# A change to a kernel

A Trainium2 kernel in raw Bass. Each change is traced through the code before it is run; then its result is given, and at the end why.

## The inputs

The reference program's inputs, by name, type and shape:

~~~text
L0_attn_seq: float32 [2, 1024, 128]
L0_attn_W_delta: float32 [128, 128]
L0_attn_b_delta: float32 [128]
L0_attn_W_value: float32 [128, 128]
L0_attn_b_value: float32 [128]
L0_ffn_weight: float32 [128, 128]
L0_ffn_alpha: float32 [1]
L0_ffn_bias: float32 [128]
L1_attn_W_Q: float32 [8, 128, 16]
L1_attn_W_K: float32 [8, 128, 16]
L1_attn_W_V: float32 [8, 128, 16]
L1_attn_W_G: float32 [128, 128]
L1_attn_W_O: float32 [128, 128]
L1_attn_gn_weight: float32 [128]
L1_attn_gn_bias: float32 [128]
L1_ffn_w_gate: float32 [128, 8]
L1_ffn_w_noise: float32 [128, 8]
L1_ffn_Wd: float32 [8, 128, 64]
L1_ffn_bd: float32 [8, 64]
L1_ffn_Wu: float32 [8, 64, 128]
L1_ffn_bu: float32 [8, 128]
~~~

## The kernel

This version passes the check below. Parts that the changes do not touch are left out, as marked.

~~~python
from contextlib import ExitStack
import numpy as np
import concourse.bass as bass
from concourse import mybir
F32 = mybir.dt.float32
F32R = mybir.dt.float32r
ALU = mybir.AluOpType
ACT = mybir.ActivationFunctionType
AX = mybir.AxisListType
P = 128
BATCH, SEQ, DIM = 2, 1024, 128
PAIRS = SEQ // P
HEADS, HEAD = 8, 16
CHUNK = 64
CHUNKS = P // CHUNK
STRIPES = 4
EXPERTS, NECK = 8, 64
DOWN = EXPERTS * NECK // P
EPS = 1e-5
LAG = 3
PEEL = 3
W_PARTS = [("delta", DIM), ("value", DIM), ("ffn", DIM), ("b_delta", 1), ("b_value", 1), ("b_ffn", 1),
           ("alpha", 1)]
V_PARTS = [("qk", 2 * DIM), ("v", DIM), ("g_logit", DIM + EXPERTS), ("o", DIM),
           ("down", EXPERTS * NECK), ("up", DOWN * DIM), ("b_down", DOWN), ("b_up", DIM),
           ("gn_w", DIM), ("gn_b", DIM)]
C_PARTS = [("identity", P), ("causal", CHUNK), ("same_head", DIM), ("even_head", 1), ("odd_head", 1),
           ("descending", BATCH * EXPERTS)]
def columns(parts):
    at, out = 0, {}
    for name, n in parts:
        out[name] = (at, at + n)
        at += n
    return out, at
W_AT, W_N = columns(W_PARTS)
V_AT, V_N = columns(V_PARTS)
C_AT, C_N = columns(C_PARTS)
def constants():
# ... lines 39 to 46 left out
    put("descending", np.tile(np.arange(EXPERTS, 0, -1), BATCH)[None, :])
# ... lines 48 to 61 left out
def two_layers(nc, x, w0, w1, const, tables, gate_rows, out):
    with ExitStack() as ctx:
        def sb(name, *shape):
            return ctx.enter_context(nc.sbuf_tensor(name, [P, *shape], F32))
        def sb_split(name, *shape):
            return [ctx.enter_context(nc.sbuf_tensor(name + part, [P, *shape], F32R)) for part in ("_high", "_low")]
        def sem(name):
            return ctx.enter_context(nc.semaphore(name))
# ... lines 70 to 76 left out
        W = {k: w0_sb[:, a:b] for k, (a, b) in W_AT.items()}
        V = {k: w1_sb[:, a:b] for k, (a, b) in V_AT.items()}
        C = {k: c_sb[:, a:b] for k, (a, b) in C_AT.items()}
# ... lines 80 to 146 left out
        state_b = sb("state_b", BATCH, DIM)
# ... lines 148 to 157 left out
        update = sb("update", BATCH, DIM)
        ps = ctx.enter_context(nc.psum_tensor("ps", [P, 8, 512], F32))
        bank_t = ps[:, 0, 0:256]
        bank_x = ps[:, 0, 256:512]
        bank_dv = ps[:, 1, :]
        bank_up = lambda p: bank_dv[:, 256:512] if isinstance(p, int) and p == PAIRS - 1 else bank_x
        bank_f = ps[:, 2, :]
        g_logits = bank_f[:, 0:BATCH * (DIM + EXPERTS)].rearrange("p (b n) -> p b n", b=BATCH)
# ... lines 166 to 171 left out
        names = """x_first x_next x_rest w0_in w1_in const_in tab_in ones_set zeros_set carry_set state_set v_split_set q_wide_set
# ... lines 173 to 178 left out
            gate_wide_in down_z0 down_z1 hidden_r0 hidden_r1 gated_h_r bias_z moe_z scores_z masked_r state_k0
            state_b_r state_k1 state_a_r y_z y_sq_r y_var_r y_vare_r y_rstd_r y_norm_r y_w_r
            gated_y_r gated_y_T gated_yT_r ret_z sig_moe_r moe_silu_r update_r out_r out_w""".split()
        S = {n: sem(n) for n in names}
        def live(p):
            return not isinstance(p, int) or 0 <= p < PAIRS
        def first(p):
            return isinstance(p, int) and p == 0
        def at_least(p, n):
            return not isinstance(p, int) or p >= n
        def through(p):
            return min(p + 1, PAIRS) if isinstance(p, int) else p + 1
        def all_steps(engine, step):
            for s in range(-1, PEEL):
                step(s)
            with engine.Fori(PEEL + 2, PAIRS + 1) as count:
                step(count - 2)
            for s in range(PAIRS - 1, PAIRS + LAG):
                step(s)
        def pair(buffer, b, p):
            return buffer[:, b, p, :] if isinstance(p, int) else buffer[:, b, bass.ds(p, 1), :]
        def both(buffer, p):
            return buffer[:, :, p, :] if isinstance(p, int) else buffer[:, :, bass.ds(p, 1), :]
        def spread(ap, n, m):
            return ap.rearrange("p (n o) -> p n o", o=1).to_broadcast([P, n, m])
        block = ctx.enter_context(nc.Block())
        @block.sync
        def _(sp):
# ... lines 207 to 215 left out
            def spread_gates(p):
                sp.wait_ge(S["gatesT_r"], p + 1)
                if not first(p):
                    sp.wait_ge(S["gate_wide_in"], p * 32)
                sp.dma_start(gate_rows, gatesT[0:EXPERTS, :]).then_inc(S["gate_rows_w"], 16)
                sp.wait_ge(S["gate_rows_w"], p * 16 + 16)
                if not first(p):
                    sp.wait_ge(S["gated_h_r"], p)
                rows = gate_rows.rearrange("(c h) t -> h c t", h=2)
                for h in range(2):
                    src = rows[h].rearrange("(o c) t -> o c t", o=1).to_broadcast([NECK, DOWN, BATCH * P])
                    sp.dma_start(gate_wide[NECK * h:NECK * (h + 1)], src).then_inc(S["gate_wide_in"], 16)
            def store(p):
                sp.wait_ge(S["out_r"], p + 1)
                o = out.rearrange("b (p t) d -> t b p d", t=P)
                for b in range(BATCH):
                    if isinstance(p, int):
                        dst = o[:, b, p, :]
                    else:
                        dst = o[:, b, bass.ds(p, 1), :]
                    sp.dma_start(dst, pair(out_sb, b, p)).then_inc(S["out_w"], 16)
            def step(s):
                if live(s - 2):
                    spread_gates(s - 2)
                if live(s - 3):
                    store(s - 3)
# ... lines 242 to 244 left out
        def _(pe):
            half = lambda b: slice(b * P, (b + 1) * P)
            def split_product(dst, left, right):
                pe.matmul(dst, left[0], right[1], start=True, stop=False)
                pe.matmul(dst, left[1], right[0], start=False, stop=False)
                return pe.matmul(dst, left[0], right[0], start=False, stop=True)
# ... lines 251 to 253 left out
            pe.wait_ge(S["const_in"], 16)
            def turn_y(p):
                pe.wait_ge(S["gated_y_r"], p + 1)
                if not (isinstance(p, int) and p == PAIRS - 1):
                    pe.wait_ge(S["moe_silu_r"], p + 1)
                for b in range(BATCH):
                    mm = pe.transpose(bank_t[:, half(b)], gated_y[:, b, :], C["identity"])
                mm.then_inc(S["gated_y_T"], 1)
            def turn_x(p):
                pe.wait_ge(S["xn0_r"], p + 1)
                if at_least(p, 2):
                    pe.wait_ge(S["xn1T_r"], p - 1)
                if at_least(p, 4):
                    pe.wait_ge(S["update_r"], p - 3)
                for b in range(BATCH):
                    mm = pe.transpose(bank_x[:, half(b)], xn0[:, b, :], C["identity"])
                mm.then_inc(S["xn0_T"], 1)
            def output(p):
                pe.wait_ge(S["gated_yT_r"], p + 1)
                for b in range(BATCH):
                    mm = pe.matmul(bank_t[:, half(b)], gated_yT[:, half(b)], V["o"], start=True, stop=True)
                mm.then_inc(S["ret_z"], 1)
            def project0(p):
                pe.wait_ge(S["xn0T_r"], p + 1)
                if first(p):
                    pe.wait_ge(S["w0_in"], 16)
                if not first(p):
                    pe.wait_ge(S["x1_r"], p)
                pe.matmul(bank_dv[:, 0:256], W["delta"], xn0T[:], start=True, stop=True)
                pe.matmul(bank_dv[:, 256:512], W["value"], xn0T[:], start=True, stop=True).then_inc(S["dv_z"], 1)
            def project_ffn(p):
                if first(p):
                    pe.wait_ge(S["tern_r"], 1)
                if at_least(p, 2):
                    pe.wait_ge(S["g_silu_r"], p - 1)
                    pe.wait_ge(S["logits_r"], p - 1)
                pe.matmul(bank_f[:, 0:256], w_tern[:], xn0T[:], start=True, stop=True).then_inc(S["ffn_z"], 1)
            def turn_gated0(p):
                pe.wait_ge(S["gated0_r"], p + 1)
                for b in range(BATCH):
                    mm = pe.transpose(bank_dv[:, half(b)], gated0[:, half(b)], C["identity"])
                mm.then_inc(S["gated0_T"], 1)
            def turn_x1(p):
                pe.wait_ge(S["xn1_r"], p + 1)
                pe.wait_ge(S["xn0T_r"], through(p + 1))
                if at_least(p, 3):
                    pe.wait_ge(S["update_r"], p - 2)
                for b in range(BATCH):
                    mm = pe.transpose(bank_t[:, half(b)], xn1[:, b, :], C["identity"])
                mm.then_inc(S["xn1_T"], 1)
            def project_qk(p):
                if first(p):
                    pe.wait_ge(S["w1_in"], 16)
                pe.wait_ge(S["xn1T_r"], p + 1)
                if not first(p):
                    pe.wait_ge(S["xn1T_low_r"], p)
                    pe.wait_ge(S["w1_high_r"], 3)
                    pe.wait_ge(S["w1_low_r"], 3)
                if not first(p):
                    pe.wait_ge(S["hidden_r1"], p)
                for b in range(BATCH):
                    dst = bank_qk[:, b * 256:b * 256 + 256]
                    if first(p):
                        mm = pe.matmul(dst, xn1T_first[:, half(b)], V["qk"], start=True, stop=True)
                    else:
                        mm = split_product(dst, [part[:, half(b)] for part in xn1T], [part[:] for part in w_qk])
                mm.then_inc(S["qk_z"], 1)
            def project_v(p):
                pe.wait_ge(S["xn1T_twice_r"], p + 1)
                if first(p):
                    pe.wait_ge(S["w_v_r"], 1)
                for b in range(BATCH):
                    for k in range(CHUNKS):
                        n = b * CHUNKS + k
                        mm = pe.matmul(bank_v[:, n * DIM:(n + 1) * DIM], xn1T_twice[:, n, :, :].rearrange("p h t -> p (h t)"),
                                       w_v[:], start=True, stop=True)
                mm.then_inc(S["v_z"], 1)
            def project_g(p):
                pe.wait_ge(S["ffn_silu_r"], through(p + 1))
                if not first(p):
                    pe.wait_ge(S["gatesT_r"], p)
                for b in range(BATCH):
                    if first(p):
                        mm = pe.matmul(g_logits[:, b, :], xn1T_first[:, half(b)], V["g_logit"],
                                       start=True, stop=True)
                    else:
                        mm = split_product(g_logits[:, b, :], [part[:, half(b)] for part in xn1T], [part[:] for part in w_g])
                mm.then_inc(S["g_z"], 1)
            def turn_qk(p):
                pe.wait_ge(S["qk_r"], p + 1)
                if not first(p):
                    pe.wait_ge(S["masked_r"], BATCH * p)
                for i in range(2):
                    for b in range(BATCH):
                        mm = pe.transpose(bank_qkT[:, (2 * i + b) * P:(2 * i + b + 1) * P], qk[:, b, i, :],
                                          C["identity"])
                mm.then_inc(S["qk_T"], 1)
            def experts_down(p):
                for c in range(DOWN):
                    if c == 2:
                        pe.wait_ge(S["v_split_r"], p + 1)
                    bank = (bank_qk, bank_v)[c // 2]
                    dst = bank[:, (c % 2) * 256:(c % 2) * 256 + 256]
                    if first(p):
                        mm = pe.matmul(dst, V["down"][:, c * P:(c + 1) * P], xn1T_first[:], start=True, stop=True)
                    else:
                        mm = split_product(dst, [part[:, c * P:(c + 1) * P] for part in w_down], [part[:] for part in xn1T])
                    if c % 2:
                        mm.then_inc(S[f"down_z{c // 2}"], 1)
            def turn_gates(p):
                pe.wait_ge(S["gates_r"], p + 1)
                pe.wait_ge(S["g_silu_r"], p + 1)
                pe.wait_ge(S["ffn_silu_r"], through(p + 2))
                for b in range(BATCH):
                    mm = pe.transpose(bank_f[0:EXPERTS, half(b)], gates[:, b, :], C["identity"])
                mm.then_inc(S["gates_T"], 1)
            def score(p, b):
                if b == 0:
                    pe.wait_ge(S["kT_r"], p + 1)
                    pe.wait_ge(S["q_wide_r"], p + 1)
                    pe.wait_ge(S["qT_r"], p + 1)
                elif not first(p):
                    pe.wait_ge(S["y_w_r"], p)
                for k in range(CHUNKS):
                    mm = pe.matmul(scores[:, b, k * 256:(k + 1) * 256], kT[:, b, k, :, :],
                                   q_wide[:, b, k, :, :].rearrange("p s i -> p (s i)"), start=True, stop=True)
                mm.then_inc(S["scores_z"], 1)
            def add_to_state(p, k):
                rows = slice(64 * k, 64 * k + 64)
                if k == 0:
                    pe.wait_ge(S["v_twice_r"], p + 1)
                    if first(p):
                        pe.wait_ge(S["state_set"], 1)
                        pe.wait_ge(S["zeros_set"], 1)
                        pe.matmul(bank_s, zeros[:, 0:P], zeros[:], start=True, stop=False, skip_group_check=True)
                    else:
                        pe.wait_ge(S["state_a_r"], p)
                else:
                    pe.wait_ge(S["state_b_r"], p + 1)
                for b in range(BATCH):
                    mm = pe.matmul(bank_s[:, b * DIM:(b + 1) * DIM], qk[rows, b, 1, :], v_twice[rows, b, k, :],
                                   start=False, stop=False, skip_group_check=True, tile_position=(64 * k, 0))
                mm.then_inc(S[f"state_k{k}"], 1)
            def read_out(p, k):
                if k == 0:
                    pe.wait_ge(S["masked_r"], BATCH * (p + 1))
                    pe.wait_ge(S["v_split_r"], p + 1)
                rows = slice(64 * k, 64 * k + 64)
                state = (state_a, state_b)[k]
                for b in range(BATCH):
                    at = b * P + k * CHUNK
                    pe.matmul(bank_y[rows, b * DIM:(b + 1) * DIM], qT[:, at:at + CHUNK], state[:, b, :],
                              start=True, stop=False, skip_group_check=True)
                    for i in range(STRIPES):
                        mm = pe.matmul(bank_y[rows, b * DIM + 32 * i:b * DIM + 32 * i + 32],
                                       masked[:, b, k, i, :], v_split[:, b, k, 32 * i:32 * i + 32],
                                       start=False, stop=(i == STRIPES - 1), skip_group_check=True)
                if k == CHUNKS - 1:
                    mm.then_inc(S["y_z"], 1)
            def experts_bias(p):
                pe.wait_ge(S["gatesT_r"], p + 1)
                pe.wait_ge(S["xn1T_r"], through(p + 2))
                pe.wait_ge(S["xn0T_r"], through(p + 3))
                if isinstance(p, int) and p > 0:
                    pe.wait_ge(S["update_r"], p)
                for b in range(BATCH):
                    mm = pe.matmul(bank_up(p)[:, half(b)], gatesT[0:EXPERTS, half(b)], V["b_up"][0:EXPERTS, :],
                                   start=(b == 0), stop=False, skip_group_check=True)
                mm.then_inc(S["bias_z"], 1)
            def experts_up(p):
                pe.wait_ge(S["gated_h_r"], p + 1)
                for b in range(BATCH):
                    for c in range(DOWN):
                        mm = pe.matmul(bank_up(p)[:, half(b)], gated_h[:, c, half(b)], V["up"][:, c * DIM:(c + 1) * DIM],
                                       start=False, stop=(c == DOWN - 1), skip_group_check=True)
                mm.then_inc(S["moe_z"], 1)
            def step(s):
                z, a, b, c, d = s + 1, s, s - 1, s - 2, s - 3
                if live(c):
                    score(c, 0)
                    score(c, 1)
                if live(d):
                    experts_bias(d)
                    if live(c) and not live(b):
                        turn_gates(c)
                    experts_up(d)
                    if not live(c):
                        turn_y(d)
                if live(c):
                    if live(b) or not live(d):
                        turn_gates(c)
                    add_to_state(c, 0)
                if live(b) and not live(c):
                    project_qk(b)
                    project_v(b)
                if live(z) and not live(b):
                    turn_x(z)
                if live(a):
                    turn_gated0(a)
                if live(c):
                    if live(b):
                        project_qk(b)
                    read_out(c, 0)
                    if live(d):
                        turn_y(d)
                    add_to_state(c, 1)
                    read_out(c, 1)
                if live(d):
                    output(d)
                if live(b):
                    if live(c):
                        project_v(b)
                    project_g(b)
                    if live(z):
                        turn_x(z)
                    turn_qk(b)
                    experts_down(b)
                if live(z):
                    project0(z)
                if live(a):
                    turn_x1(a)
                if live(z):
                    project_ffn(z)
            all_steps(pe, step)
        @block.scalar
        def _(act):
            act.dma_start(c_sb[:], const).then_inc(S["const_in"], 16)
            act.wait_ge(S["zeros_set"], 1)
            act.activation(table_load[:], zeros[:, 0:1], ACT.Sigmoid)
            def norm0_out(p):
                act.wait_ge(S["xn0_T"], p + 1)
                if not first(p):
                    act.wait_ge(S["ffn_z"], p)
                act.copy(xn0T[:], bank_x).then_inc(S["xn0T_r"], 1)
            def sigmoids0(p):
                if first(p):
                    act.wait_ge(S["w0_in"], 16)
                    act.wait_ge(S["neg_b_r"], 1)
                act.wait_ge(S["dv_z"], p + 1)
                if not first(p):
                    act.wait_ge(S["drive_r"], p)
                act.activation(delta[:], bank_dv[:, 0:256], ACT.Sigmoid, bias=W["b_delta"]).then_inc(S["delta_r"], 1)
                if not first(p):
                    act.wait_ge(S["scan_r"], 2 * p)
                act.activation(keep[:], bank_dv[:, 0:256], ACT.Sigmoid, bias=neg_b_delta[:], scale=-1.0).then_inc(S["keep_r"], 1)
                act.wait_ge(S["ffn_z"], p + 1)
                if not first(p):
                    act.wait_ge(S["ffn_silu_r"], p)
                act.activation(sig_ffn[:], bank_f[:, 0:256], ACT.Sigmoid, bias=W["b_ffn"]).then_inc(S["sig_ffn_r"], 1)
            def norm1_out(p):
                act.wait_ge(S["xn1_T"], p + 1)
                if not first(p):
                    act.wait_ge(S["down_z1"], p)
                chunks = bank_t.rearrange("p (n o t) -> p n o t", o=1, t=CHUNK).to_broadcast([P, BATCH * CHUNKS, 2, CHUNK])
                act.copy(xn1T_twice[:], chunks).then_inc(S["xn1T_twice_r"], 1)
                dst = xn1T_first if first(p) else xn1T[0]
                act.copy(dst[:], bank_t).then_inc(S["xn1T_r"], 1)
            def weights_high():
                act.wait_ge(S["w1_in"], 16)
                for name, w in (("qk", w_qk), ("g_logit", w_g), ("down", w_down)):
                    act.copy(w[0][:], V[name]).then_inc(S["w1_high_r"], 1)
            def v_out(p):
                act.wait_ge(S["v_z"], p + 1)
                if first(p):
                    act.wait_ge(S["v_split_set"], 1)
                else:
                    act.wait_ge(S["y_z"], p)
                act.copy(v_twice[:].rearrange("p b k d -> p (b k d)"), bank_v).then_inc(S["v_twice_r"], 1)
                for h in range(2):
                    rows = slice(64 * h, 64 * h + 64)
                    of_heads = lambda a: a.rearrange("p (s h d) -> p s h d", h=2, d=HEAD)[:, :, h, :]
                    ins = act.copy(of_heads(v_split[rows].rearrange("p b k d -> p (b k d)")), of_heads(bank_v[rows]))
                ins.then_inc(S["v_split_r"], 1)
            def gate_sigmoid(p):
                act.wait_ge(S["g_z"], p + 1)
                if not first(p):
                    act.wait_ge(S["g_silu_r"], p)
                act.activation(sig_g[:], g_logits[:, :, 0:DIM], ACT.Sigmoid).then_inc(S["sig_g_r"], 1)
            def shares(p):
                act.wait_ge(S["margin_r"], p + 1)
                if not first(p):
                    act.wait_ge(S["gates_r"], p)
                act.activation(share1[:], margin[:], ACT.Sigmoid).then_inc(S["share1_r"], 1)
                act.activation(share2[:], margin[:], ACT.Sigmoid, scale=-1.0).then_inc(S["share2_r"], 1)
            def qk_out(p):
                act.wait_ge(S["qk_T"], p + 1)
                if not first(p):
                    act.wait_ge(S["y_z"], p)
                keys = bank_qkT[:, 256:512].rearrange("p (b k j) -> p (b k) j", b=BATCH, k=CHUNKS)
                spots = kT[:].rearrange("p b k h j -> p (b k) h j")
                act.activation(spots[:, :, 0, :], keys, ACT.Copy, scale=C["even_head"])
                act.activation(spots[:, :, 1, :], keys, ACT.Copy, scale=C["odd_head"]).then_inc(S["kT_r"], 1)
                if first(p):
                    act.wait_ge(S["q_wide_set"], 1)
                for i in range(STRIPES):
                    rows = slice(32 * i, 32 * i + 32)
                    ins = act.copy(q_wide[rows, :, :, i, :].rearrange("p b k j -> p (b k) j"),
                                   bank_qkT[rows, 0:256].rearrange("p (n j) -> p n j", j=CHUNK))
                ins.then_inc(S["q_wide_r"], 1)
                act.copy(qT[:], bank_qkT[:, 0:256]).then_inc(S["qT_r"], 1)
            def gates_out(p):
                act.wait_ge(S["gates_T"], p + 1)
                if not first(p):
                    act.wait_ge(S["bias_z"], p)
                    act.wait_ge(S["gate_rows_w"], p * 16)
                act.copy(gatesT[0:EXPERTS, :], bank_f[0:EXPERTS, 0:256]).then_inc(S["gatesT_r"], 1)
            def experts_relu(p):
                for c in range(DOWN):
                    if c % 2 == 0:
                        act.wait_ge(S[f"down_z{c // 2}"], p + 1)
                    if c == 0 and not first(p):
                        act.wait_ge(S["gated_h_r"], p)
                    bank = (bank_qk, bank_v)[c // 2]
                    ins = act.activation(hidden[:, c, :], bank[:, (c % 2) * 256:(c % 2) * 256 + 256], ACT.Relu,
                                         bias=V["b_down"][:, c:c + 1])
                    if c % 2:
                        ins.then_inc(S[f"hidden_r{c // 2}"], 1)
            def y_out(p):
                act.wait_ge(S["gated_y_T"], p + 1)
                if isinstance(p, int):
                    if p > 0:
                        act.wait_ge(S["ret_z"], p)
                else:
                    act.wait_ge(S["moe_z"], p + 1)
                act.copy(gated_yT[:], bank_t).then_inc(S["gated_yT_r"], 1)
            def group_square(p):
                act.wait_ge(S["y_z"], p + 1)
                if not first(p):
                    act.wait_ge(S["y_var_r"], p)
                act.activation(y_sq[:].rearrange("p g d -> p (g d)"), bank_y, ACT.Square).then_inc(S["y_sq_r"], 1)
            def moe_sigmoid(p):
                act.wait_ge(S["moe_z"], p + 1)
                act.wait_ge(S["masked_r"], BATCH * (p + 1))
                act.activation(sig_moe[:], bank_up(p), ACT.Sigmoid, scale=0.5).then_inc(S["sig_moe_r"], 1)
            def step(s):
                z, a, b, c, d = s + 1, s, s - 1, s - 2, s - 3
                if live(b) and live(c):
                    norm1_out(b)
                if live(a):
                    sigmoids0(a)
                if live(b) and not live(c):
                    norm1_out(b)
                if live(c):
                    shares(c)
                    if live(b):
                        experts_relu(c)
                    gates_out(c)
                    if not live(b):
                        experts_relu(c)
                if live(d):
                    moe_sigmoid(d)
                    y_out(d)
                if live(c):
                    group_square(c)
                if live(b):
                    v_out(b)
                    gate_sigmoid(b)
                    if first(b):
                        weights_high()
                if live(z):
                    norm0_out(z)
                if live(b):
                    qk_out(b)
            all_steps(act, step)
        @block.vector
        def _(dve):
            dve.memset(ones[:], 1.0).then_inc(S["ones_set"], 1)
            dve.memset(carry[:], 0.0).then_inc(S["carry_set"], 1)
            def ternary_mean():
                dve.wait_ge(S["w0_in"], 16)
                dve.tensor_reduce(abs_sum[:], W["ffn"], AX.X, ALU.add, apply_absolute_value=True).then_inc(S["abs_sum_r"], 1)
                dve.tensor_scalar(neg_b_delta[:], W["b_delta"], -1.0, None, ALU.mult).then_inc(S["neg_b_r"], 1)
            def ternary_weights():
                dve.wait_ge(S["abs_total"], 1)
                dve.tensor_scalar(threshold[:, 0:1], bank_f[:, 0:1], 1.0 / (DIM * DIM), 0.7, ALU.mult, ALU.mult).then_inc(S["threshold_m"], 1)
                dve.wait_ge(S["threshold_m"], 1)
                dve.tensor_scalar(threshold[:, 1:2], threshold[:, 0:1], -1.0, None, ALU.mult).then_inc(S["threshold_r"], 1)
                dve.wait_ge(S["threshold_r"], 1)
                dve.tensor_scalar(above[:], W["ffn"], threshold[:, 0:1], None, ALU.is_gt).then_inc(S["above_r"], 1)
                dve.tensor_scalar(below[:], W["ffn"], threshold[:, 1:2], None, ALU.is_lt).then_inc(S["below_r"], 1)
                dve.wait_ge(S["above_r"], 1)
                dve.wait_ge(S["below_r"], 1)
                dve.tensor_tensor(above[:], above[:], below[:], ALU.subtract).then_inc(S["tern_sign"], 1)
                dve.wait_ge(S["tern_sign"], 1)
                dve.tensor_scalar(w_tern[:], above[:], W["alpha"], None, ALU.mult).then_inc(S["tern_r"], 1)
            def centre_values():
                dve.wait_ge(S["w1_in"], 16)
                dve.tensor_reduce(v_sum[:], V["v"].rearrange("p (h d) -> p h d", d=HEAD), AX.X, ALU.add).then_inc(S["v_sum_r"], 1)
                dve.wait_ge(S["v_sum_r"], 1)
                dve.scalar_tensor_tensor(w_v[:].rearrange("p (h d) -> p h d", d=HEAD), spread(v_sum[:], HEADS, HEAD), -1.0 / HEAD,
                                         V["v"].rearrange("p (h d) -> p h d", d=HEAD), ALU.mult, ALU.add).then_inc(S["w_v_r"], 1)
            def normalise(p, buffer, moments, rstd, xn, n):
                dve.wait_ge(S[f"rstd{n}_r"], p + 1)
                dve.wait_ge(S[f"moments{n}_r"], p + 1)
                for b in range(BATCH):
                    ins = dve.tensor_scalar(xn[:, b, :], pair(buffer, b, p), moments[:, b, 0:1], rstd[:, b:b + 1],
                                            ALU.subtract, ALU.mult)
                ins.then_inc(S[f"xn{n}_r"], 1)
            def norm0_stats(p, b):
                dve.wait_ge(S["x_first"], 16)
                if b == 0 and not first(p):
                    near = isinstance(p, int) and p < 3
                    dve.wait_ge(S["x_next" if near else "x_rest"], 16 * BATCH)
                ins = dve.bn_stats(stats0[:, b, :], pair(x_sb, b, p))
                if b == BATCH - 1:
                    ins.then_inc(S["stats0_r"], 1)
            def norm0_moments(p):
                dve.wait_ge(S["x_first"], 16)
                dve.wait_ge(S["stats0_r"], p + 1)
                if not first(p):
                    dve.wait_ge(S["xn0_r"], p)
                for b in range(BATCH):
                    ins = dve.bn_aggr(moments0[:, b, :], stats0[:, b, :])
                ins.then_inc(S["moments0_r"], 1)
            def norm0(p):
                if not first(p):
                    dve.wait_ge(S["xn0_T"], p)
                normalise(p, x_sb, moments0, rstd0, xn0, 0)
            def driven(p):
                dve.wait_ge(S["delta_r"], p + 1)
                dve.wait_ge(S["keep_r"], p + 1)
                if not first(p):
                    dve.wait_ge(S["scan_r"], 2 * p)
                dve.scalar_tensor_tensor(drive[:], bank_dv[:, 256:512], W["b_value"], delta[:], ALU.add,
                                         ALU.mult).then_inc(S["drive_r"], 1)
            def recurrence(p, b):
                dve.wait_ge(S["drive_r"], p + 1)
                if first(p):
                    dve.wait_ge(S["carry_set"], 1)
                elif b == 0:
                    dve.wait_ge(S["carry_r"], p)
                    dve.wait_ge(S["gated0_r"], p)
                at = slice(b * P, (b + 1) * P)
                dve.tensor_tensor_scan(scan[:, b, :], keep[:, at], drive[:, at], carry[:, b:b + 1],
                                       ALU.mult, ALU.add).then_inc(S["scan_r"], 1)
            def silu0(p):
                dve.wait_ge(S["sig_ffn_r"], p + 1)
                if not first(p):
                    dve.wait_ge(S["gated0_r"], p)
                dve.scalar_tensor_tensor(ffn_silu[:], bank_f[:, 0:256], W["b_ffn"], sig_ffn[:], ALU.add,
                                         ALU.mult).then_inc(S["ffn_silu_r"], 1)
            def carry_over(p):
                dve.wait_ge(S["scan_r"], p * 2 + 2)
                dve.tensor_copy(carry[:], scan[:, :, P - 1]).then_inc(S["carry_r"], 1)
            def residual0(p):
                dve.wait_ge(S["gated0_T"], p + 1)
                dve.tensor_tensor(both(x1_sb, p), bank_dv[:, 0:256].rearrange("p (b d) -> p b d", b=BATCH), both(x_sb, p),
                                  ALU.add).then_inc(S["x1_r"], 1)
            def norm1_stats(p):
                dve.wait_ge(S["x_first"], 16)
                dve.wait_ge(S["x1_r"], p + 1)
                for b in range(BATCH):
                    ins = dve.bn_stats(stats1[:, b, :], pair(x1_sb, b, p))
                ins.then_inc(S["stats1_r"], 1)
            def norm1_moments(p):
                dve.wait_ge(S["x_first"], 16)
                dve.wait_ge(S["stats1_r"], p + 1)
                if not first(p):
                    dve.wait_ge(S["xn1_r"], p)
                for b in range(BATCH):
                    ins = dve.bn_aggr(moments1[:, b, :], stats1[:, b, :])
                ins.then_inc(S["moments1_r"], 1)
            def norm1(p):
                if not first(p):
                    dve.wait_ge(S["xn1_T"], p)
                normalise(p, x1_sb, moments1, rstd1, xn1, 1)
            def rotate(p):
# ... lines 721 to 725 left out
                for i, dst in enumerate((by_cos, by_sin)):
                    t = tab[:, p, i, :] if isinstance(p, int) else tab[:, bass.ds(p, 1), i, :].rearrange("p o d -> p (o d)")
                    for b in range(BATCH):
                        ins = dve.tensor_tensor(dst[:, b, :].rearrange("p (c t) -> p c t", t=2),
# ... lines 730 to 732 left out
            def gate_silu(p):
                dve.wait_ge(S["sig_g_r"], p + 1)
                if not first(p):
                    dve.wait_ge(S["g_b_r"], p)
                dve.tensor_tensor(g_silu[:], g_logits[:, :, 0:DIM], sig_g[:], ALU.mult).then_inc(S["g_silu_r"], 1)
            def logits_out(p):
                dve.wait_ge(S["sig_g_r"], p + 1)
                dve.tensor_copy(logits[:], g_logits[:, :, DIM:]).then_inc(S["logits_r"], 1)
            def largest(p, n):
                dve.wait_ge(S[("logits_r", "rest_r")[n - 1]], p + 1)
                values, top = ((logits, top1), (rest, top2))[n - 1]
                dve.tensor_reduce(top[:], values[:], AX.X, ALU.max).then_inc(S[f"top{n}_r"], 1)
            def where_largest(p, n):
                values, top = ((logits, top1), (rest, top2))[n - 1]
                dve.wait_ge(S[f"top{n}_r"], p + 1)
                dve.tensor_tensor(is_top[:], values[:], spread(top[:], BATCH, EXPERTS), ALU.is_equal).then_inc(S[f"istop{n}_r"], 1)
            def order_keys(p, n):
                dve.wait_ge(S[f"istop{n}_r"], p + 1)
                dve.tensor_tensor(is_top[:], is_top[:], C["descending"].rearrange("p (b e) -> p b e", b=BATCH),
                                  ALU.mult).then_inc(S[f"firstkey{n}_r"], 1)
            def first_key(p, n):
                dve.wait_ge(S[f"firstkey{n}_r"], p + 1)
                dve.tensor_reduce(first_at[:], is_top[:], AX.X, ALU.max).then_inc(S[f"first{n}_r"], 1)
            def one_hot(p, n):
                dve.wait_ge(S[f"first{n}_r"], p + 1)
                hot = (hot1, hot2)[n - 1]
                if n == 1 and not first(p):
                    dve.wait_ge(S["gates_r"], p)
                dve.tensor_tensor(hot[:], is_top[:], spread(first_at[:], BATCH, EXPERTS), ALU.is_equal).then_inc(S[f"hot{n}_r"], 1)
            def without_first(p):
                dve.wait_ge(S["hot1_r"], p + 1)
                dve.scalar_tensor_tensor(rest[:], hot1[:], -3.0e38, logits[:], ALU.mult, ALU.add).then_inc(S["rest_r"], 1)
            def lead(p):
                dve.wait_ge(S["top2_r"], p + 1)
                dve.tensor_tensor(margin[:], top1[:], top2[:], ALU.subtract).then_inc(S["margin_r"], 1)
            def weigh(p):
                dve.wait_ge(S["share1_r"], p + 1)
                dve.wait_ge(S["share2_r"], p + 1)
                dve.wait_ge(S["hot2_r"], p + 1)
                dve.tensor_tensor(hot1[:], hot1[:], spread(share1[:], BATCH, EXPERTS), ALU.mult).then_inc(S["part1_r"], 1)
                dve.tensor_tensor(hot2[:], hot2[:], spread(share2[:], BATCH, EXPERTS), ALU.mult).then_inc(S["part2_r"], 1)
                dve.wait_ge(S["part1_r"], p + 1)
                dve.wait_ge(S["part2_r"], p + 1)
                if not first(p):
                    dve.wait_ge(S["gates_T"], p)
                dve.tensor_tensor(gates[:], hot1[:], hot2[:], ALU.add).then_inc(S["gates_r"], 1)
            def gate_hidden(p):
                dve.wait_ge(S["hidden_r1"], p + 1)
                dve.wait_ge(S["gate_wide_in"], p * 32 + 32)
                if not first(p):
                    dve.wait_ge(S["moe_z"], p)
                dve.tensor_tensor(gated_h[:], hidden[:], gate_wide[:], ALU.mult).then_inc(S["gated_h_r"], 1)
            def mask_scores(p, b):
                if first(p):
                    dve.wait_ge(S["const_in"], 16)
                dve.wait_ge(S["scores_z"], BATCH * p + b + 1)
                if b == 0 and not first(p):
                    dve.wait_ge(S["y_z"], p)
                causal = C["causal"].rearrange("p (o i) -> p o i", o=1).to_broadcast([P, CHUNKS * STRIPES, CHUNK])
                dve.tensor_tensor(masked[:, b].rearrange("p k s i -> p (k s) i"),
                                  scores[:, b, :].rearrange("p (n i) -> p n i", i=CHUNK), causal,
                                  ALU.mult).then_inc(S["masked_r"], 1)
            def state_out(p, k):
                dve.wait_ge(S[f"state_k{k}"], p + 1)
                dst, done = ((state_b, "state_b_r"), (state_a, "state_a_r"))[k]
                if k == 0 and not first(p):
                    dve.wait_ge(S["y_z"], p)
                same = C["same_head"].rearrange("p (o d) -> p o d", o=1).to_broadcast([P, BATCH, DIM])
                dve.tensor_tensor(dst[:], bank_s.rearrange("p (b d) -> p b d", b=BATCH), same, ALU.mult).then_inc(S[done], 1)
            def group_weigh(p):
                dve.wait_ge(S["g_w_r"], p + 1)
                dve.wait_ge(S["y_sq_r"], p + 1)
                if not first(p):
                    dve.wait_ge(S["y_norm_r"], p)
                dve.tensor_tensor(y_w[:].rearrange("p g d -> p (g d)"), bank_y, g_w[:].rearrange("p b d -> p (b d)"),
                                  ALU.mult).then_inc(S["y_w_r"], 1)
            def group_variance(p):
                dve.wait_ge(S["y_sq_r"], p + 1)
                if not first(p):
                    dve.wait_ge(S["y_vare_r"], p)
                dve.tensor_reduce(y_var[:], y_sq[:], AX.X, ALU.add).then_inc(S["y_var_r"], 1)
            def moe_out(p):
                dve.wait_ge(S["sig_moe_r"], p + 1)
                dve.wait_ge(S["y_rstd_r"], p + 1)
                dve.scalar_tensor_tensor(moe_silu[:], bank_up(p), 0.5, sig_moe[:], ALU.mult,
                                         ALU.mult).then_inc(S["moe_silu_r"], 1)
            def combine(p):
                dve.wait_ge(S["ret_z"], p + 1)
                dve.wait_ge(S["moe_silu_r"], p + 1)
                dve.wait_ge(S["y_rstd_r"], p + 1)
                dve.tensor_tensor(update[:].rearrange("p b d -> p (b d)"), bank_t, moe_silu[:],
                                  ALU.mult).then_inc(S["update_r"], 1)
            def step(s):
                z, a, b, c, d = s + 1, s, s - 1, s - 2, s - 3
                if live(c):
                    largest(c, 1)
                if live(z):
                    norm0_stats(z, 0)
                if live(c):
                    where_largest(c, 1)
                if live(z):
                    norm0_stats(z, 1)
                if live(c):
                    order_keys(c, 1)
                if live(z):
                    norm0_moments(z)
                    if first(z):
                        ternary_mean()
                    if not live(c):
                        norm0(z)
                    if first(z):
                        ternary_weights()
                if live(c):
                    first_key(c, 1)
                    one_hot(c, 1)
                    without_first(c)
                    largest(c, 2)
                    where_largest(c, 2)
                    lead(c)
                if live(a):
                    driven(a)
                if live(c):
                    order_keys(c, 2)
                if live(a):
                    recurrence(a, 0)
                if live(c):
                    first_key(c, 2)
                if live(a):
                    recurrence(a, 1)
                if live(c):
                    one_hot(c, 2)
                if live(a):
                    silu0(a)
                if live(c):
                    weigh(c)
                    mask_scores(c, 0)
                    mask_scores(c, 1)
                if live(a):
                    carry_over(a)
                if live(z):
                    if live(c):
                        norm0(z)
                if live(d):
                    moe_out(d)
                if live(c):
                    state_out(c, 0)
                if live(b):
                    if not live(c):
                        rotate(b)
                if live(a):
                    residual0(a)
                if live(b):
                    if live(c):
                        rotate(b)
                if live(a):
                    norm1_stats(a)
                    norm1_moments(a)
                if live(c):
                    state_out(c, 1)
                if live(d):
                    combine(d)
                if live(c):
                    group_weigh(c)
                    group_variance(c)
                if live(a):
                    norm1(a)
                    if first(a):
                        centre_values()
                if live(b):
                    gate_silu(b)
                    logits_out(b)
                if live(c):
                    gate_hidden(c)
            all_steps(dve, step)
        @block.gpsimd
        def _(pool):
            pool.memset(zeros[:], 0.0).then_inc(S["zeros_set"], 1)
            pool.memset(state_a[:], 0.0).then_inc(S["state_set"], 1)
            pool.memset(v_split[:], 0.0).then_inc(S["v_split_set"], 1)
            pool.memset(q_wide[:], 0.0).then_inc(S["q_wide_set"], 1)
            pool.memset(neg_half[:], -0.5).then_inc(S["neg_half_set"], 1)
            def inverse_root(p, moments, var, rstd, n):
                pool.wait_ge(S["neg_half_set"], 1)
                pool.wait_ge(S[f"moments{n}_r"], p + 1)
                pool.tensor_scalar(var[:], moments[:, :, 1], EPS, 1.0, ALU.add, ALU.mult).then_inc(S[f"var{n}_r"], 1)
                pool.wait_ge(S[f"var{n}_r"], p + 1)
                if not first(p):
                    pool.wait_ge(S[f"xn{n}_r"], p)
                pool.tensor_tensor(rstd[:], var[:], neg_half[:, 0:BATCH], ALU.pow).then_inc(S[f"rstd{n}_r"], 1)
            def weights_low():
                pool.wait_ge(S["w1_in"], 16)
                for i, (name, w) in enumerate((("qk", w_qk), ("g_logit", w_g), ("down", w_down))):
                    pool.wait_ge(S["w1_high_r"], i + 1)
                    pool.tensor_tensor(w[1][:], V[name], w[0][:].bitcast(F32), ALU.subtract).then_inc(S["w1_low_r"], 1)
            def norm1_low(p):
                pool.wait_ge(S["xn1T_r"], p + 1)
                pool.wait_ge(S["down_z1"], p)
                pool.tensor_tensor(xn1T[1][:].rearrange("p (n t) -> p n t", t=CHUNK), xn1T_twice[:, :, 0, :],
                                   xn1T[0][:].bitcast(F32).rearrange("p (n t) -> p n t", t=CHUNK),
                                   ALU.subtract).then_inc(S["xn1T_low_r"], 1)
            def gate0(p):
                pool.wait_ge(S["scan_r"], p * 2 + 2)
                pool.wait_ge(S["ffn_silu_r"], p + 1)
                if not first(p):
                    pool.wait_ge(S["gated0_T"], p)
                pool.tensor_tensor(gated0[:], scan[:].rearrange("p b t -> p (b t)"), ffn_silu[:], ALU.mult).then_inc(S["gated0_r"], 1)
            def rotate(p):
                pool.wait_ge(S["rot2_r"], p + 1)
                if not first(p):
                    pool.wait_ge(S["state_k1"], p)
                o = qk[:].rearrange("p b i (c t) -> p (b i c) t", t=2)
                c = by_cos[:].rearrange("p b (c t) -> p (b c) t", t=2)
                n = by_sin[:].rearrange("p b (c t) -> p (b c) t", t=2)
                pool.tensor_tensor(o[:, :, 0], c[:, :, 0], n[:, :, 1], ALU.subtract)
                pool.tensor_tensor(o[:, :, 1], c[:, :, 1], n[:, :, 0], ALU.add).then_inc(S["qk_r"], 1)
            def group_root(p):
                pool.wait_ge(S["neg_half_set"], 1)
                pool.wait_ge(S["y_var_r"], p + 1)
                pool.tensor_scalar(y_vare[:], y_var[:], 1.0 / HEAD, EPS, ALU.mult, ALU.add).then_inc(S["y_vare_r"], 1)
                pool.wait_ge(S["y_vare_r"], p + 1)
                if not first(p):
                    pool.wait_ge(S["y_norm_r"], p)
                pool.tensor_tensor(y_rstd[:], y_vare[:], neg_half[:], ALU.pow).then_inc(S["y_rstd_r"], 1)
            def gate_affine(p):
                if first(p):
                    pool.wait_ge(S["w1_in"], 16)
                pool.wait_ge(S["g_silu_r"], p + 1)
                if not first(p):
                    pool.wait_ge(S["y_w_r"], p)
                    pool.wait_ge(S["gated_y_r"], p)
                wide = lambda a: a.rearrange("p (o d) -> p o d", o=1).to_broadcast([P, BATCH, DIM])
                pool.tensor_tensor(g_w[:], g_silu[:], wide(V["gn_w"]), ALU.mult).then_inc(S["g_w_r"], 1)
                pool.tensor_tensor(g_b[:], g_silu[:], wide(V["gn_b"]), ALU.mult).then_inc(S["g_b_r"], 1)
            def group_norm(p):
                pool.wait_ge(S["y_rstd_r"], p + 1)
                pool.wait_ge(S["y_w_r"], p + 1)
                pool.tensor_tensor(y_norm[:], y_w[:], spread(y_rstd[:], BATCH * HEADS, HEAD), ALU.mult).then_inc(S["y_norm_r"], 1)
            def group_out(p):
                pool.wait_ge(S["y_norm_r"], p + 1)
                pool.wait_ge(S["g_b_r"], p + 1)
                pool.wait_ge(S["y_w_r"], p + 1)
                pool.tensor_tensor(gated_y[:].rearrange("p b d -> p (b d)"), y_norm[:].rearrange("p g d -> p (g d)"),
                                   g_b[:].rearrange("p b d -> p (b d)"), ALU.add).then_inc(S["gated_y_r"], 1)
            def residual1(p):
                pool.wait_ge(S["update_r"], p + 1)
                pool.tensor_tensor(both(out_sb, p), update[:], both(x1_sb, p), ALU.add).then_inc(S["out_r"], 1)
            def step(s):
                z, a, b, c, d = s + 1, s, s - 1, s - 2, s - 3
                if live(d):
                    group_norm(d)
                if live(z):
                    inverse_root(z, moments0, var0, rstd0, 0)
                if live(b) and not first(b):
                    norm1_low(b)
                if live(a):
                    gate0(a)
                if live(d):
                    group_out(d)
                if live(c):
                    gate_affine(c)
                if live(b):
                    rotate(b)
                if live(a):
                    inverse_root(a, moments1, var1, rstd1, 1)
                if first(b):
                    weights_low()
                if live(d):
                    residual1(d)
                if live(c):
                    group_root(c)
            all_steps(pool, step)
def kernel(L0_attn_seq, L0_attn_W_delta, L0_attn_b_delta, L0_attn_W_value, L0_attn_b_value, L0_ffn_weight,
# ... lines 1005 to 1026 left out
    args = [nc.dram_tensor(k, v.shape, F32, kind="ExternalInput").ap() for k, v in arrays.items()]
    gate_rows = nc.dram_tensor("gate_rows", (EXPERTS, BATCH * P), F32, kind="Internal").ap()
    out = nc.dram_tensor("out", (BATCH, SEQ, DIM), F32, kind="ExternalOutput").ap()
# ... lines 1030 to 1033 left out
~~~

## The check

Each version is built for the chip and then run in the instruction-level simulator with its race detector on. The run must end, and the outputs must be finite and agree with the reference within bounds. A version can fail by a data race, a semaphore race, a deadlock, NaN or inf, wrong values, a read of memory that it has not written, or a refusal by the build. The simulator fills memory that was never written with NaN and refuses most reads of bytes that still belong to an earlier tile.

## Change 1, to the kernel above

~~~diff
--- before.py
+++ after.py
@@ -398,6 +398,8 @@
                 if k == 0:
                     pe.wait_ge(S["masked_r"], BATCH * (p + 1))
                     pe.wait_ge(S["v_split_r"], p + 1)
+                else:
+                    pe.wait_ge(S["state_b_r"], p + 1)
                 rows = slice(64 * k, 64 * k + 64)
                 state = (state_a, state_b)[k]
                 for b in range(BATCH):
@@ -429,20 +431,24 @@
                 mm.then_inc(S["moe_z"], 1)
             def step(s):
                 z, a, b, c, d = s + 1, s, s - 1, s - 2, s - 3
+                if live(d) and not live(a):
+                    experts_bias(d)
+                    experts_up(d)
                 if live(c):
                     score(c, 0)
+                    if not live(b):
+                        turn_gates(c)
                     score(c, 1)
-                if live(d):
+                if live(d) and live(a):
                     experts_bias(d)
-                    if live(c) and not live(b):
-                        turn_gates(c)
                     experts_up(d)
-                    if not live(c):
-                        turn_y(d)
-                if live(c):
-                    if live(b) or not live(d):
+                if live(c):
+                    if live(b):
                         turn_gates(c)
                     add_to_state(c, 0)
+                if live(d) and not live(b):
+                    turn_y(d)
+                    output(d)
                 if live(b) and not live(c):
                     project_qk(b)
                     project_v(b)
@@ -454,16 +460,19 @@
                     if live(b):
                         project_qk(b)
                     read_out(c, 0)
-                    if live(d):
+                    if live(d) and live(b):
                         turn_y(d)
-                    add_to_state(c, 1)
+                    if live(b):
+                        add_to_state(c, 1)
                     read_out(c, 1)
-                if live(d):
+                if live(d) and live(b):
                     output(d)
                 if live(b):
-                    if live(c):
+                    if live(c) and live(a):
                         project_v(b)
                     project_g(b)
+                    if not live(a):
+                        project_v(b)
                     if live(z):
                         turn_x(z)
                     turn_qk(b)
@@ -597,17 +606,23 @@
                     shares(c)
                     if live(b):
                         experts_relu(c)
-                    gates_out(c)
-                    if not live(b):
-                        experts_relu(c)
+                        gates_out(c)
                 if live(d):
                     moe_sigmoid(d)
+                if live(c) and not live(b):
+                    gates_out(c)
+                if live(d):
                     y_out(d)
+                if live(c) and not live(b):
+                    experts_relu(c)
                 if live(c):
                     group_square(c)
                 if live(b):
-                    v_out(b)
+                    if live(a):
+                        v_out(b)
                     gate_sigmoid(b)
+                    if not live(a):
+                        v_out(b)
                     if first(b):
                         weights_high()
                 if live(z):
@@ -865,6 +880,8 @@
                     silu0(a)
                 if live(c):
                     weigh(c)
+                    if live(d) and not live(b):
+                        moe_out(d)
                     mask_scores(c, 0)
                     mask_scores(c, 1)
                 if live(a):
@@ -872,7 +889,7 @@
                 if live(z):
                     if live(c):
                         norm0(z)
-                if live(d):
+                if live(d) and (live(b) or not live(c)):
                     moe_out(d)
                 if live(c):
                     state_out(c, 0)
@@ -887,20 +904,26 @@
                 if live(a):
                     norm1_stats(a)
                     norm1_moments(a)
-                if live(c):
+                if live(c) and live(b):
                     state_out(c, 1)
                 if live(d):
                     combine(d)
                 if live(c):
+                    if not live(b):
+                        group_variance(c)
                     group_weigh(c)
-                    group_variance(c)
+                    if live(b):
+                        group_variance(c)
                 if live(a):
                     norm1(a)
                     if first(a):
                         centre_values()
                 if live(b):
+                    if not live(a):
+                        logits_out(b)
                     gate_silu(b)
-                    logits_out(b)
+                    if live(a):
+                        logits_out(b)
                 if live(c):
                     gate_hidden(c)
             all_steps(dve, step)
~~~

### Trace

1. The hunks in order.
 - PE `read_out`: for k=1 a wait on `state_b_r`, in every trip.
 - PE `step`: when `a` is dead, `experts_bias(d)` and `experts_up(d)` go to the front (bank 0 through `bank_x`, or bank 1 for p=7). When `b` is dead, `turn_gates(c)` sits between the two scores (`bank_f`) and `turn_y`/`output` come before `read_out` (`bank_t`).
 - PE: `add_to_state(c, 1)` is dropped when `b` is dead (`bank_s`, `state_k1`). With `a` dead, `project_g` precedes `project_v`.
 - ACT: `gates_out` and `experts_relu` move around `moe_sigmoid`/`y_out` when `b` is dead; `v_out` swaps with `gate_sigmoid` when `a` is dead.
 - DVE: `moe_out` moves before the masks, `state_out(c, 1)` is dropped, `group_variance`/`group_weigh` swap, `logits_out`/`gate_silu` swap.

2. Which trips differ? `all_steps` gives s=-1..2, symbolic s=3..6, then s=7..10. Symbolic indices are always live, so only the added wait reaches the loop. At s=7, a=7 is live. At s=-1..2 `d` is dead, and every live `b` has a live `a`. The new orders apply at s=8 (b=7, c=6, d=5) and s=9 (c=7, d=6).
 Each call occurs once: at s=1 `project_v(0)` runs in the `live(b) and not live(c)` branch, and both later branches are false. `moe_out(6)` runs in the `weigh` branch only, and `moe_out(7)` in the later one only.

3. Added wait: `state_b_r >= p+1`. `state_out(p,0)` increments it after `state_k0`, from `add_to_state(p,0)`, earlier on PE. For p<7 `add_to_state(p,1)` already waits for that value. For p=7 this wait replaces it: DVE reaches `state_out(7,0)` after `moe_out(6)` and the masks, and none of them needs `read_out(7,1)`. So `state_b` is written before it is read.

4. Does anything need the dropped work? `state_k1` stops at 7; pool `rotate(p)` waits for p, at most 7. `state_a_r` also stops at 7; `add_to_state(7,0)` wants 7, supplied by `state_out(6,1)` at s=8. No pair 8 reads `state_a`. The printed part of DVE `rotate` is incomplete, but its last call is `rotate(7)` at s=8, before the dropped work.

5. PE s=8: may `experts_bias(5)` write bank 0 this early? It waits for `xn1T_r` 8 (`norm1_out(7)`, the last read of `bank_t` for xn1), `xn0T_r` 8, and `update_r` 5, meaning `combine(4)`, which follows `moe_out(4)` on DVE. All earlier bank-0 readers are covered. `gatesT_r` 6 and `gated_h_r` 6 come from s=7. `norm1_out(7)` needs `down_z1` 7, from `experts_down(6)` at s=7. The bias with `start` and the accumulating matmuls are adjacent on PE, so no other matmul clears bits in bank 0 between them.

6. PE s=8 continued. `score(6,·)` now follows; its waits come from s=7 work. `moe_sigmoid(5)` waits for `masked_r` 14, which DVE produces before its `moe_out(5)`, so that chain has no cycle. `turn_y(5)` waits for `moe_silu_r` 6, closing bank 0 against both readers.

7. `project_g(7)` before `project_v(7)`: `gatesT_r` 7 covers the old reader of `bank_f`, and `turn_gates(6)` already waited for `gates_r` and `g_silu_r` 7. The low part of `xn1T` was awaited in `project_qk(7)`. `project_v(7)` overwrites `bank_v`, whose reader `experts_relu(6)` is covered by `hidden_r1` 7 in `project_qk(7)`. ACT takes `g_z` 8 then `v_z` 8, in PE's order. `experts_down(7)` waits for `v_split_r` 8 later, and `v_out(7)` needs only `y_z` 7 and `v_z` 8. No circle.

8. DVE s=8: `logits_out(7)` first. It waits for `sig_g_r` 8, so ACT has left `bank_f`. The previous `logits` readers lie earlier on DVE, and `largest(6,2)` waited for `rest_r`, so they are finished. `gate_silu(7)` waits for `g_b_r` 7, from `gate_affine(6)`; that needs `gated_y_r` 6 and `y_w_r` 6. Available.

9. PE s=9. `experts_bias(6)` waits for `gatesT_r` 7 and `update_r` 6 (`combine(5)` at s=8); `experts_up(6)` for `gated_h_r` 7 (`gate_hidden(6)`, end of s=8). `gate_hidden(6)` needs `gate_wide_in` 224, from `spread_gates(6)` after `gatesT_r` 7. `score(7,0)` needs `qk_out(7)` at s=8. `turn_gates(7)` needs `gates_r` 8: `weigh(7)` waits for `shares(7)`, first on ACT, and `gates_T` 7. `score(7,1)` wants `y_w_r` 7, from s=8.

10. Could DVE's early `moe_out(6)` block the masks and PE together? It waits for `sig_moe_r` 7 and `y_rstd_r` 7. ACT's `moe_sigmoid(6)` needs `moe_z` 7, already issued on PE before the scores, and `masked_r` 14, from s=8. `y_rstd_r` 7 needs only `group_variance(6)`. The chain ends in s=8.
 `sig_moe` is overwritten by `moe_sigmoid(6)`: `moe_z` 7 follows `update_r` 6, after `moe_out(5)`, its reader.

11. `turn_y(6)`/`output(6)` before `read_out(7,0)`. `turn_y` waits for `gated_y_r` 7 and `moe_silu_r` 7, so ACT and DVE have finished with `bank_x` in bank 0; `combine(5)` finished through `update_r` 6. `output(6)` waits for `gated_yT_r` 7; ACT reaches `y_out(6)` after `gates_out(7)`, whose waits are `gates_T` 8, `bias_z` 7 and `gate_rows_w` 112, all from PE or SP work already possible. The `gatesT` overwrite is therefore guarded against both readers.
 The reuse of `gated_y` by `group_out(7)` waits for `y_w_r` 8, which follows `y_z` 8; `turn_y(6)` still precedes `read_out(7,1)` on PE, and matmuls complete in program order by the Trainium skill's page "TensorE: Matmul & The Clock Gate".

12. `read_out(7,·)` needs `masked_r` 16, from both masks, which come after `moe_out(6)` and before `state_out(7,0)`. `bank_y` reuse is held by `score(7,1)`'s `y_w_r` 7, while `group_weigh` waits for `y_sq_r`, so both previous readers are done. The exact overlay of scores and `bank_y` is unprinted; these waits cover either placement.

13. The group swap: `group_variance(7)` waits for `y_sq_r` 8 and `y_vare_r` 7 and reads only `y_sq`. `group_weigh(7)` keeps `g_w_r` 8, `y_sq_r` 8 and `y_norm_r` 7. ACT's `experts_relu(7)` needs `down_z` 8 and `gated_h_r` 7, then `group_square(7)` gets `y_z` 8. DVE's `gate_hidden(7)` is last and receives `hidden_r1` 8 and, from `spread_gates(7)`, 256.
 Does `combine(6)` overwrite `update` before `residual1(5)` reads it? `y_rstd_r` 7 comes from `group_root(6)`, behind `residual1(5)` on pool; that pairing is untouched by the diff.

14. s=10: bias, up, `turn_y(7)`, `output(7)`. `update_r` 7 frees `bank_t`; the expert sum lies in bank 1, so moe reads do not meet bank 0. `y_out(7)` waits for `ret_z` 7. All outputs are produced.

15. No unordered access and no circular wait was found; each semaphore touched keeps a single producer in ascending order. The riskiest new access is the early bank-0 write by `experts_bias` at s=8, closed by `pe.wait_ge(S["update_r"], p)` with the `xn1T_r` and `xn0T_r` waits. Close second is `read_out(7,1)` on `state_b`, closed by the added wait. The values computed are unchanged, because the dropped state update has no reader. The forecast is a pass.

Verdict before the run: it passes the check (chance of passing: 90 in 100).

### Result

The version passed the check.

## Why change 1 passed

A near version failed with a data race:

~~~text
RaceCondition: Single-core race (core 0)
READ(state_b) without proper synchronization with prior op WRITE(state_b) which is DVE instruction #389, but this READ is only synchronized with DVE instructions through #388.
Prior Instruction I-1718 : DVE TensorTensor wait:S[y_z]>=7 out=[dt.float32@state_b_set:[[256, 128], [1, 256]]] in=[dt.float32@ps_set+3584:[[4096, 128], [1, 256]], dt.float32@c_sb_set+192:[[338, 128], [0, 2], [1, 128]]] op=AluOpType.mult  update:S[state_b_r]++1
[cut]
~~~

From that version to this one:

~~~diff
--- before.py
+++ after.py
@@ -399,4 +399,6 @@
                     pe.wait_ge(S["masked_r"], BATCH * (p + 1))
                     pe.wait_ge(S["v_split_r"], p + 1)
+                else:
+                    pe.wait_ge(S["state_b_r"], p + 1)
                 rows = slice(64 * k, 64 * k + 64)
                 state = (state_a, state_b)[k]
~~~

The riskiest point is the read of `state_b` in `read_out(7, 1)`. At s=9 `b` is 8 and dead, so `if live(b):` skips `add_to_state(c, 1)`. That call carried `pe.wait_ge(S["state_b_r"], p + 1)`, which in earlier pairs stood on PE just before `read_out(c, 1)`. For pair 7 nothing older replaces it: `read_out(7, 0)` waits for `masked_r` 16 and `v_split_r` 8, and on DVE the masks come before `state_out(7, 0)`. The new `else:` branch restores the wait, so PE waits for `state_b_r` 8.

The near version lacks only those two lines. Its message names the write as DVE instruction #389, I-1718, waiting on `S[y_z]>=7`, with input `ps_set+3584` (bank 7) and update `state_b_r`. In the code only `state_out(7, 0)` fits: k=0, p=7. The printed part of the message does not name the reading instruction; in the printed code only `read_out(7, 1)` reads `state_b` after that write. "Through #388" fits PE's wait on the second mask of pair 7, the DVE instruction just before that write.

The rule comes from the message: a read must be synchronized with the writing engine's instructions through the prior write, not only through an earlier instruction of the same engine. The code shows which wait supplies this. The run settles nothing about the chip.

The trace in hindsight. The forecast was right. Step 3 decided it: the added wait replaces the one lost with `add_to_state(7, 1)`, and the near version's race confirms that it is needed. Step 15 ranks this access only second.

Step 6 is false: "`moe_sigmoid(5)` waits for `masked_r` 14". `BATCH * (p + 1)` gives 12, already reached by the masks of pair 5 at s=7; 14 belongs to pair 6, as step 10 has it.

Step 10 is false: "`y_rstd_r` 7 needs only `group_variance(6)`". `group_root(6)` also waits for `y_norm_r` 6, from `group_norm(5)` earlier at s=8, so the conclusion stands.

The pass shows, for the simulator, that neither the unprinted placement of scores against `bank_y` in step 12 nor the partly unseen `rotate` of step 4 causes a fault; it does not show what that placement is.

To carry over. When a call is dropped in a drain trip because its result has no reader, list the semaphore waits inside it and check whether a later instruction on the same engine relied on them for another buffer.
